# A change to a kernel

A Trainium2 kernel in raw Bass. Each change is traced through the code before it is run; then its result is given, and at the end why.

## The kernel

This version passes the check below. Parts that the changes do not touch are left out, as marked.

~~~python
from contextlib import ExitStack
import concourse.bass as bass
from concourse import mybir
ALU = mybir.AluOpType
ACT = mybir.ActivationFunctionType
AX = mybir.AxisListType
F32 = mybir.dt.float32
F32R = mybir.dt.float32r
BF16 = mybir.dt.bfloat16
I32 = mybir.dt.int32
P = 128
D = 512
KC = D // P
H = 8
HD = D // H
T = 125
# ... lines 17 to 19 left out
FAR = 1000000
GAP = -3.0e38
WS = D
SRC, DST, EW, RANKB = WS + H, WS + H + 1, WS + H + 2, WS + H + 3
ROW = RANKB + 1
FIELDS = ROW - WS
TDST, TDIAG, THIRD = range(3)
class Tile:
# ... lines 28 to 32 left out
    def buf(self, m=2):
        return self.c % m
    def use(self, m=2):
        return self.c // m if self.turn is None else self.turn * (self.unroll // m) + self.c // m
    def early(self, k):
        return self.turn is None and self.c < k
# ... lines 39 to 51 left out
def build(nc, x, src, dst, attr, ew, node_vec, ln_g, ln_b, wq, bq, wk, bk, wv, bv, w1, b1, w2, b2,
          w01, w11, gb1, w02, w12g, gb2, out):
    N = x.shape[0]
    E = src.shape[0]
    NT, ET = N // T, E // T
# ... lines 57 to 60 left out
    SCALE = HD ** -0.5
# ... lines 62 to 64 left out
    by_src = dram("by_src", (E, ROW), F32)
# ... lines 66 to 72 left out
    neigh = dram("neigh", (E, 2 * D), F32)
# ... lines 74 to 76 left out
    src_col = src.rearrange("(p t) -> p t", p=T)
    dst_col = dst.rearrange("(p t) -> p t", p=T)
    ew_col = ew.rearrange("(p t) -> p t", p=T)
    whole = ExitStack()
    def holder(stack):
        def sb(name, shape, dt=F32):
            return stack.enter_context(nc.sbuf_tensor(name, shape, dt))
        def ps(name, shape=(P, D)):
            return stack.enter_context(nc.psum_tensor(name, list(shape), F32))
        return sb, ps
    part_sems = []
    def sem(name):
        part_sems.append(nc.alloc_semaphore(name))
        return part_sems[-1]
# ... lines 91 to 94 left out
    def sems(name, n=2):
        return [sem(f"{name}_buf{i}") for i in range(n)]
# ... lines 97 to 116 left out
    whole.enter_context(nc.allow_non_contiguous_dma(reason="small columns"))
    with whole:
        sb, _ = holder(whole)
# ... lines 120 to 125 left out
        def edge_w(name):
            return [edge_weights.enter_context(nc.sbuf_tensor(f"{name}_{p}", [P, KC, D], F32R, side="right")) for p in ("hi", "lo")]
# ... lines 128 to 131 left out
        neigh_b = sb("neigh_b", [P, 2 * D])
        node_of = sb("node_of", [P, MID], I32)
        ones, before = sb("ones", [P, P]), sb("before", [P, P])
# ... lines 135 to 148 stand in the diff
            xh = [[sb(f"xh{j}_{b}", [T, D]) for b in range(2)] for j in range(2)]
            hi = [[sb(f"p_hi{j}_{b}", [P, KC, P], F32R) for b in range(2)] for j in range(2)]
            lo = [[sb(f"p_lo{j}_{b}", [P, KC, P], F32R) for b in range(2)] for j in range(2)]
            tp = [ps(f"p_tp{j}") for j in range(2)]
            got_x = [sems("got_xs", 4), sems("got_xd", 4)]
            sent_row = sems("sent_row", 4)
            p_place = sem("p_place")
            p_stats, p_aggr, p_dev, p_rec, p_xh = sem("p_stats"), sem("p_aggr"), sem("p_dev"), sem("p_rec"), sem("p_xh")
            p_t, p_hi, p_lo = sem("p_t"), sem("p_hi"), sem("p_lo")
            p_mm = [sem(f"p_mm_{n}") for n in "qkv"]
            p_q, p_k, p_v, p_qk, p_sc, p_row = sem("p_q"), sem("p_k"), sem("p_v"), sem("p_qk"), sem("p_sc"), sem("p_row")
            p_rank = [sem("p_rank_src"), sem("p_rank_dst")]
# ... lines 161 to 166 left out
            def project_gpsimd(pool, ahead):
                bound = {"N": pool.to_reg(N - 1), "E": pool.to_reg(E - 1)}
                def fetch(a):
                    b4, n = a.buf(4), a.use(4)
# ... lines 171 to 174 left out
                    for j in range(2):
                        alone(pool)
                        pool.indirect_dma_start(xg[j][b4][:, :], None, x,
                                                bass.IndirectOffsetOnAxis(ap=edge_i[:, j, a.t:a.t + 1], axis=0),
                                                bounds_check=bound["N"], oob_is_err=False).then_inc(got_x[j][b4], 16)
# ... lines 180 to 185 left out
                def send_row(a):
# ... lines 187 to 193 stand in the diff
                    at(fetch, a.later(4))
# ... lines 195 to 199 left out
                def send_places(first, end):
                    for t in range(first, end):
                        alone(pool)
                        pool.indirect_dma_start(order, bass.IndirectOffsetOnAxis(ap=place_i[:, t:t + 1], axis=0), node_i[:, t:t + 1], None,
# ... lines 204 to 251 left out
            def project_vector(dve, ahead):
                def stats(a):
# ... lines 254 to 260 stand in the diff
                        dve.wait_ge(p_stats, 2 * a.t + 1 + j)
                        alone(dve)
                        last = nc.vector.bn_aggr(mv[b][:, j, :], st[b][:, j, :])
                    last.then_inc(p_aggr, 1)
                def reciprocal(a):
                    b = a.buf()
                    dve.wait_ge(p_dev, a.t + 1)
                    nc.vector.reciprocal(rs[b][:, :, 1:2], rs[b][:, :, 0:1]).then_inc(p_rec, 1)
                def norm(a):
                    b, b4 = a.buf(), a.buf(4)
                    dve.wait_ge(p_rec, a.t + 1)
# ... lines 272 to 278 stand in the diff
                    b = a.buf()
                    dve.wait_ge(p_hi, a.t + 1)
                    for j in range(2):
                        last = nc.vector.tensor_tensor(lo[j][b][:, :, 0:T], chunks(tp[j][:, :]), hi[j][b][:, :, 0:T].bitcast(F32),
# ... lines 283 to 294 stand in the diff
                    dve.wait_ge(p_mm[0], a.t + 1)
                    if not a.early(2):
                        dve.wait_ge(p_qk, a.t - 1)
                    nc.vector.tensor_tensor(qs[b][:, :], qkv[0][b][0:T, :], q_bias[:, :], ALU.add).then_inc(p_q, 1)
                def k_rows(a):
                    b = a.buf()
                    dve.wait_ge(p_mm[1], a.t + 1)
                    nc.vector.tensor_tensor(ks[b][:, :], qkv[1][b][0:T, :], k_bias[:, :], ALU.add).then_inc(p_k, 1)
                def v_rows(a):
                    b = a.buf()
                    dve.wait_ge(p_mm[2], a.t + 1)
# ... lines 306 to 315 stand in the diff
                    nc.vector.tensor_reduce(score[b][:, :], qk[b][:, :].rearrange("p (h d) -> p h d", h=H), axis=AX.X, op=ALU.add)\
                        .then_inc(p_sc, 1)
# ... lines 318 to 324 stand in the diff
                    at(v_rows, a.later(-1))
# ... lines 326 to 340 left out
                    at(low, a.later(1))
                if ahead:
                    steps_ahead(norms, *ahead, ET, UN)
                    return
                place(Tile(None, 0, UN, ET))
                tiles(dve, step, ET, UN, after=1)
            def project_tensor(pe, ahead):
                def turn(a):
                    b = a.buf()
# ... lines 350 to 352 left out
                    for j in range(2):
                        last = transpose_tile(tp[j], xh[j][b], ident)
                    last.then_inc(p_t, 1)
                def project(a, n):
                    b = a.buf()
                    side, w, free = ((0, q_w, p_q), (1, k_w, p_k), (1, v_w, p_v))[n]
# ... lines 359 to 374 left out
            with ExitStack() as ph0:
# ... lines 376 to 380 left out
                number_c = sb0("number_c", [T, ET], I32)
# ... lines 382 to 386 left out
                ends_i, part_i = sb0("ends_i", [T, 2 * ET], I32), sb0("part_i", [T, 2 * ET], I32)
# ... lines 388 to 394 left out
                c_lane, c_end, c_one, c_count = (sem(f"c_{n}") for n in ("lane", "end", "one", "count"))
                c_f, c_run, c_tot, c_shift, c_off = (sem(f"c_{n}") for n in ("f", "run", "tot", "shift", "off"))
# ... lines 397 to 399 left out
                w_in, number_made = sems("w_in", 3), sems("number_made")
                small_in, rows_in, edge_in, norm_in = sem("small_in"), sem("rows_in"), sem("edge_in"), sem("norm_in")
                bias_in = sem("bias_in")
                made, ident0, ident1, eps_made = sem("made"), sem("ident0"), sem("ident1"), sem("eps_made")
                w_high, w_done, bias_mm, bias_done = sem("w_high"), sem("w_done"), sem("bias_mm"), sem("bias_done")
                keys_done, far_out = sem("keys_done"), sem("far_out")
                block = nc.Block()
# ... lines 407 to 414 stand in the diff
                        sp.dma_start(b[:, :], row_for_all(v)).then_inc(bias_in, 16)
                    sp.dma_start(edge_f[:, 2, :], ew_col).then_inc(small_in, 16)
# ... lines 417 to 424 left out
                def _(act):
# ... lines 426 to 432 left out
                    for i, w in enumerate((q_w, k_w, v_w)):
                        act.wait_ge(w_in[i], 16)
                        for k in range(KC):
                            last = nc.scalar.activation(w[0][:, k, :], stage[i][:, k, :], ACT.Copy, scale=gain[:, k:k + 1])
# ... lines 437 to 440 left out
                                act.dma_start(node_row[rows, :], row_for_all(dst)[rows, :]).then_inc(rows_in, 16)
# ... lines 442 to 447 stand in the diff
                    nc.gpsimd.iota(key_row[:, 0, :].bitcast(I32), [[1, E]], base=-CENTRE, channel_multiplier=0).then_inc(number_made[0], 1)
                    nc.gpsimd.iota(number_c[:, :], [[1, ET]], base=-CENTRE, channel_multiplier=ET).then_inc(made, 1)
                    nc.gpsimd.iota(far[:, :, :].rearrange("p t f -> p (t f)"), [[0, 4 * NT]], base=FAR, channel_multiplier=0).then_inc(made, 1)
# ... lines 451 to 454 left out
                    nc.gpsimd.affine_select(out=ident[:, :], in_=ident[:, :], compare_op=ALU.not_equal, fill=1.0,
                                            base=0, pattern=[[-1, P]], channel_multiplier=1).then_inc(ident1, 1)
                    pool.wait_ge(edge_in, 32)
                    project_gpsimd(pool, True)
                    pool.wait_ge(c_made, 4)
                    nc.gpsimd.affine_select(out=before[:, :], in_=before[:, :], compare_op=ALU.is_gt, fill=0.0,
                                            base=0, pattern=[[1, P]], channel_multiplier=-1).then_inc(c_made, 1)
                    nc.gpsimd.iota(key_row[:, 1, :].bitcast(I32), [[1, E]], base=-CENTRE, channel_multiplier=0).then_inc(number_made[1], 1)
                @block.vector
                def _(dve):
                    for i, v in enumerate((EPS, EPS / 4, EPS / 2.25)):
                        nc.vector.memset(eps[:, i:i + 1], v).then_inc(eps_made, 1)
                    def edge_ends():
                        dve.wait_ge(c_made, 2)
# ... lines 469 to 476 stand in the diff
                        dve.wait_ge(c_end, 4)
# ... lines 478 to 527 left out
                    def keys(j):
                        dve.wait_ge(number_made[j], 1)
                        nc.vector.scalar_tensor_tensor(key_row[:, j, :], node_row[:, :], float(E), key_row[:, j, :].bitcast(I32),
# ... lines 531 to 537 left out
                    dve.wait_ge(made, 2)
                    dve.wait_ge(rows_in, MOVED)
# ... lines 540 to 548 stand in the diff
                    bias(1)
                    project_vector(dve, (-3, 0))
                    dve.wait_ge(vec_in, 16)
                    nc.vector.tensor_copy(far[:, :, TDIAG].bitcast(F32), vec[:, :]).then_inc(vec_done, 1)
                    nc.vector.tensor_scalar(far[:, :, THIRD].bitcast(F32), vec[:, :], 1.0 / 3.0, None, ALU.mult).then_inc(vec_done, 1)
# ... lines 554 to 584 left out
                    project_tensor(pe, True)
            end_part()
# ... lines 587 to 593 stand in the diff
                qkv = [[ps1(f"p_{n}{b}") for b in range(d)] for n, d in zip("qkv", (2, 2, 1))]
                block = ph1.enter_context(nc.Block())
# ... lines 596 to 608 left out
        m_all = whole.enter_context(nc.sbuf_tensor("m_all", [P, ET, D], F32))
# ... lines 610 to 619 left out
        with ExitStack() as ph:
# ... lines 621 to 623 left out
            QT = 4
            NB = ET // QT
# ... lines 626 to 673 left out
            def _(pool):
# ... lines 675 to 678 left out
                nc.gpsimd.affine_select(out=turn0[:, :], in_=turn0[:, :], compare_op=ALU.not_equal, fill=1.0,
                                        base=-(T - 1), pattern=[[1, T]], channel_multiplier=4 * T).then_inc(s_turn, 1)
                pool.wait_ge(s_pos, 2)
                nc.gpsimd.affine_select(out=last_row[:, :], in_=last_row[:, :], compare_op=ALU.not_equal, fill=1.0,
                                        base=-(T - 1), pattern=[[0, 1]], channel_multiplier=1).then_inc(s_pos, 1)
# ... lines 684 to 809 left out
            def _(pe):
# ... lines 811 to 869 left out
                for t in range(ET):
                    nc.tensor.transpose(three[0:T, t * H:(t + 1) * H], run[0:H, t * T:(t + 1) * T], ident[0:H, 0:H])
                    last = nc.tensor.transpose(three[0:T, (ET + t) * H:(ET + t + 1) * H], gap[0:H, t * T:(t + 1) * T], ident[0:H, 0:H])
# ... lines 873 to 876 left out
        dcol = whole.enter_context(nc.sbuf_tensor("dcol", [TC, ET, 4], F32))
# ... lines 878 to 891 stand in the diff
            match = [sb(f"match{b}", [T, 2, T], F32R) for b in range(2)]
            KEYS = ET - 5
            key_row = m_all[0:T, KEYS:ET, :].rearrange("p t d -> p (t d)")[:, 0:E]
# ... lines 895 to 898 left out
            x1 = [sb(f"x1_{b}", [T, D]) for b in range(2)]
# ... lines 900 to 906 stand in the diff
            a_f, a_brow, a_dslot, a_look, a_src = sems("a_f", 5), sem("a_brow"), sem("a_dslot"), sem("a_look"), sem("a_src")
            a_w, a_w_hi, a_w_lo, a_wh, a_wl, a_tot_lo = sem("a_w"), sem("a_w_hi"), sem("a_w_lo"), sem("a_wh"), sem("a_wl"), sem("a_tot_lo")
            a_field, a_prep, a_order = sem("a_field"), sem("a_prep"), sem("a_order")
            (a_m, a_wv, a_sum, a_tot, a_val, a_tv, a_hv, a_lv, a_attn, a_u, a_y, a_st, a_ag, a_dev, a_rec, a_off,
             a_x1, a_tx, a_hx, a_lx, a_mmm, a_mcp, a_zmm, a_zcp, a_zero) = (
                sem(f"a_{n}") for n in ("m", "wv", "sum", "tot", "val", "tv", "hv", "lv", "attn", "u", "y", "st", "ag",
                                        "dev", "rec", "off", "x1", "tx", "hx", "lx", "mmm", "mcp", "zmm", "zcp", "zero"))
            UN = 4
            block = ph.enter_context(nc.Block())
# ... lines 916 to 950 left out
            @block.gpsimd
# ... lines 952 to 969 stand in the diff
                        pool.wait_ge(a_u, a.t - 2)
                        pool.wait_ge(a_x[b], 16 * a.use(3))
                    alone(pool)
                    pool.indirect_dma_start(xrow[b][:, :], None, x, bass.IndirectOffsetOnAxis(ap=node_src[:, a.t:a.t + 1], axis=0),
                                            bounds_check=bound["N"], oob_is_err=False).then_inc(a_x[b], 16)
                def fetch_fields(t):
                    pool.wait_ge(a_f[t % 5], 16 * (t // 5))
                    alone(pool)
                    pool.indirect_dma_start(fields_src[:, t, :], None, table_rows, bass.IndirectOffsetOnAxis(ap=node_src[:, t:t + 1], axis=0),
# ... lines 979 to 1058 left out
            def _(act):
# ... lines 1060 to 1079 left out
                def norm(a):
                    b = a.buf()
                    act.wait_ge(a_off, a.t + 1)
                    if not a.early(2):
                        act.wait_ge(a_tx, a.t - 1)
                        act.wait_ge(a_x1_out[b], MOVED * a.use())
                    nc.scalar.activation(x1[b][:, :], y[b][:, :], ACT.Identity, scale=rs[b][:, 1:2], bias=rs[b][:, 2:3]).then_inc(a_x1, 1)
                def high_x(a):
# ... lines 1088 to 1091 left out
                    nc.scalar.activation(hi_x[b][:, :, 0:T], chunks(tp_x[:, :]), ACT.Copy).then_inc(a_hx, 1)
                def keep_m(a):
                    act.wait_ge(a_mmm, a.t + 1)
                    act.wait_ge(a_f[a.buf(5)], 16 * a.use(5) + 16)
# ... lines 1096 to 1102 stand in the diff
                    act.wait_ge(a_zmm, a.t + 1)
                    if not a.early(2):
                        act.wait_ge(a_z_out[b], MOVED * a.use())
                    nc.scalar.activation(z[b][:, :], z_ps[0:T, :], ACT.Copy).then_inc(a_zcp, 1)
# ... lines 1107 to 1117 left out
            def _(dve):
# ... lines 1119 to 1141 left out
                def values(a):
# ... lines 1143 to 1145 left out
                    nc.vector.tensor_tensor(vals[b][:, :].rearrange("p (h d) -> p h d", h=H), sum_ps[b][0:T, :].rearrange("p (h d) -> p h d", h=H),
                                            rec_den[:, bass.ds(a.t, 1), :].rearrange("p o h -> p h o").to_broadcast([T, H, HD]),
# ... lines 1148 to 1153 left out
                def add(a):
                    b, n = a.buf(), a.use()
                    dve.wait_ge(a_attn, a.t + 1)
# ... lines 1157 to 1163 stand in the diff
                    nc.vector.bn_stats(st[b][:, :], y[b][:, :]).then_inc(a_st, 1)
                    dve.wait_ge(a_st, a.t + 1)
                    alone(dve)
                    nc.vector.bn_aggr(mv[b][:, :], st[b][:, :]).then_inc(a_ag, 1)
                def scale(a):
                    b = a.buf()
                    dve.wait_ge(a_dev, a.t + 1)
                    nc.vector.reciprocal(rs[b][:, 1:2], rs[b][:, 0:1]).then_inc(a_rec, 1)
                    dve.wait_ge(a_rec, a.t + 1)
                    nc.vector.tensor_scalar(rs[b][:, 2:3], mv[b][:, 0:1], rs[b][:, 1:2], -1.0, ALU.mult, ALU.mult).then_inc(a_off, 1)
# ... lines 1174 to 1240 left out
        sb, ps = holder(whole)
        NX, NS = 8, 3
        xs = [sb(f"n_xs{b}", [P, D]) for b in range(NX)]
        x1s = [sb(f"n_x1_{b}", [P, D]) for b in range(8)]
        st, mv, rs = ([[sb(f"n_{n}{j}_{b}", [P, s]) for b in range(2)] for j in range(2)]
# ... lines 1246 to 1248 left out
        s2 = [sb(f"n_s{b}", [P, D]) for b in range(NS)]
# ... lines 1250 to 1261 left out
        def rows_of(c):
            return min(P, REST - P * c)
        def share(first, end, i, steps):
            return range(first + (end - first) * i // steps, first + (end - first) * (i + 1) // steps)
        def uses(c, m, start=0):
            return (c - start) // m + 1 if c >= start else 0
# ... lines 1268 to 1270 left out
        def column(c, f):
            return fields[0:rows_of(c), c, f:f + 1]
# ... lines 1273 to 1317 left out
        def nodes_scalar(act, k):
# ... lines 1319 to 1352 left out
            def finish(c):
                m, b = rows_of(c), c % 2
                act.wait_ge(n_off2, c + 1)
                row = s2[c % NS][0:m, :]
# ... lines 1357 to 1363 left out
        def nodes_vector(dve, k):
# ... lines 1365 to 1407 left out
            def hidden2(c):
                m, row = rows_of(c), mm2[c % 2]
# ... lines 1410 to 1478 left out
        def sum_by_dst(first, k0, k1):
# ... lines 1480 to 1483 left out
            with ExitStack() as ph:
# ... lines 1485 to 1555 left out
                def _(dve):
                    def prepare(a):
                        b4 = a.buf(4)
# ... lines 1559 to 1601 left out
        end_part()
        with ExitStack() as ph:
# ... lines 1604 to 1610 stand in the diff
            out_ps = ps("h_out")
            h_nb, h_store = sems("h_nb", 4), sems("h_store")
            h_fill, h_t, h_hi, h_lo, h_mm, h_pre, h_z = (sem(f"h_{n}") for n in ("fill", "t", "hi", "lo", "mm", "pre", "z"))
            UN = 4
            block = ph.enter_context(nc.Block())
            @block.sync
            def _(sp):
                def step(a):
                    b = a.buf()
                    sp.wait_ge(h_z, a.t + 1)
                    for rows in PARTS:
                        sp.dma_start(z2_rows[bass.ds(a.t * T, T), :][rows, :], z[b][rows, :]).then_inc(h_store[b], 16)
# ... lines 1623 to 1628 left out
            def _(pool):
                bound = {"E": pool.to_reg(E - 1)}
                nodes = NodePool(pool)
                def fetch(a):
                    b4, n = a.buf(4), a.use(4)
# ... lines 1634 to 1637 left out
                    pool.indirect_dma_start(hnb[b4][:, :], None, neigh1, bass.IndirectOffsetOnAxis(ap=in_place[:, a.t:a.t + 1], axis=0),
                                            bounds_check=bound["E"], oob_is_err=False).then_inc(h_nb[b4], 16)
# ... lines 1640 to 1646 left out
            def _(act):
                def fill(a):
# ... lines 1649 to 1655 stand in the diff
                    if not a.early(2):
                        act.wait_ge(h_mm, a.t - 1)
                    nc.scalar.activation(hi[b][:, :, 0:T], chunks(tp[b][:, :]), ACT.Relu).then_inc(h_hi, 1)
                def keep(a):
                    b, n = a.buf(), a.use()
# ... lines 1661 to 1663 left out
                    nc.scalar.activation(z[b][:, :], out_ps[0:T, :], ACT.Copy).then_inc(h_z, 1)
# ... lines 1665 to 1673 left out
            def _(dve):
                def add(a):
                    b, b4, n = a.buf(), a.buf(4), a.use(4)
# ... lines 1677 to 1683 stand in the diff
                    dve.wait_ge(h_hi, a.t + 1)
                    nc.vector.scalar_tensor_tensor(lo[b][:, :, 0:T], chunks(tp[b][:, :]), 0.0, hi[b][:, :, 0:T].bitcast(F32),
# ... lines 1686 to 1717 left out
        with ExitStack() as ph:
            sb, ps = holder(ph)
# ... lines 1720 to 1729 stand in the diff
            def of_src(r):
                return r < ET
            def mid(r):
# ... lines 1733 to 1744 stand in the diff
            @block.sync
            def _(sp):
                def load(r):
                    m, b = height(r), r % 8
                    if r >= 8:
                        sp.wait_ge(r_s, r - 7)
                    if of_src(r):
                        for rows in PARTS:
                            sp.dma_start(x1r[b][rows, :], x1_src[T * r:T * r + T, :][rows, :]).then_inc(r_x1[b], 16)
                    else:
                        first = P * (r - ET)
                        sp.dma_start(x1r[b][0:m, :], x1_mid[first:first + m, :]).then_inc(r_x1[b], 16)
# ... lines 1757 to 1773 stand in the diff
                    pool.wait_ge(r_nb[r % NB], 16 * uses(r, NB))
                    if not of_src(r):
                        pool.wait_ge(r_m[r % 8], 16 * uses(r, 8, ET + (r - ET) % 8))
                    if r >= 2:
                        pool.wait_ge(r_t, r - 1)
# ... lines 1779 to 1788 stand in the diff
                    last(fetch_nb, k + 4)
                    last(send, k - 3)
            @block.scalar
            def _(act):
                def fill(r):
                    if r >= NB:
                        act.wait_ge(r_h2, r - NB + 1)
                    nc.scalar.activation(nb[r % NB][:, :], neigh_b[:, :], ACT.Copy).then_inc(r_fill, 1)
                def high(r):
                    m, b = height(r), r % 2
# ... lines 1799 to 1802 left out
                def deviation(r):
                    m, b = height(r), r % 2
# ... lines 1805 to 1807 left out
                    nc.scalar.activation(rs[1][b][0:m, 0:1], mv[1][b][0:m, 1:2], ACT.Sqrt, bias=eps[0:m, 2:3]).then_inc(r_dev, 1)
# ... lines 1809 to 1815 stand in the diff
                    last(fill, k + 5)
# ... lines 1817 to 1819 left out
            def _(dve):
                def low(r):
                    m, b = height(r), r % 2
# ... lines 1823 to 1825 left out
                def hidden(r):
                    m, row = height(r), mm[r % 4]
                    dve.wait_ge(r_mm, r + 1)
# ... lines 1829 to 1845 stand in the diff
                    alone(dve)
                    nc.vector.bn_aggr(mv[1][b][0:m, :], st[1][b][0:m, :]).then_inc(r_ag, 1)
                def scale(r):
                    m, b = height(r), r % 2
                    dve.wait_ge(r_dev, r + 1)
                    nc.vector.reciprocal(rs[1][b][0:m, 1:2], rs[1][b][0:m, 0:1]).then_inc(r_rec, 1)
                def offset(r):
                    m, b = height(r), r % 2
                    dve.wait_ge(r_rec, r + 1)
                    nc.vector.tensor_scalar(rs[1][b][0:m, 2:3], mv[1][b][0:m, 0:1], rs[1][b][0:m, 1:2], -1.0, ALU.mult, ALU.mult)\
                        .then_inc(r_off, 1)
                for b in range(NS):
                    dve.wait_ge(n_out[b], 16 * uses(FREE - 1, NS, b))
                for k in range(0, LAST + 4):
                    last(scale, k - 3)
                    last(hidden, k - 2)
                    last(offset, k - 3)
# ... lines 1863 to 1867 left out
            def _(pe):
                def turn(r):
# ... lines 1870 to 1872 left out
                    transpose_tile(tp[r % 4], h1[r % 2], ident, height(r)).then_inc(r_t, 1)
# ... lines 1874 to 1902 left out
~~~

## The check

Each version is built for the chip and then run in the instruction-level simulator with its race detector on. The run must end, and the outputs must be finite and agree with the reference within bounds. A version can fail by a data race, a semaphore race, a deadlock, NaN or inf, wrong values, a read of memory that it has not written, or a refusal by the build. The simulator fills memory that was never written with NaN and refuses most reads of bytes that still belong to an earlier tile.

## Change 1, to the kernel above

~~~diff
--- before.py
+++ after.py
@@ -135,14 +135,15 @@
         with ExitStack() as ph:
             sb, ps = holder(ph)
             q_bias, k_bias, v_bias = (sb(f"{n}_bias", [T, D]) for n in "qkv")
-            edge_i = sb("edge_i", [T, 2, ET], I32)
+            edge_i = sb("edge_i", [P, 2, ET], I32)
             edge_f = sb("edge_f", [T, 3, ET])
             attr_s = sb("attr_s", [T, ET, H])
             key_row = sb("key_row", [T, 2, E])
             key_col = sb("key_col", [T, 2, ET])
             sums = sb("sums", [T, 2, ET])
-            xg = [[sb(f"xg{j}_{b}", [T, D]) for b in range(4)] for j in range(2)]
-            rank_i = [sb(f"rank_i{b}", [T, 1], I32) for b in range(4)]
+            xg = [[sb(f"xg{j}_{b}", [P, D]) for b in range(4)] for j in range(2)]
+            rank_i = sb("rank_i", [P, ET], I32)
+            p_far = sem("p_far")
             st = [sb(f"st{b}", [T, 2, 6]) for b in range(2)]
             mv = [sb(f"mv{b}", [T, 2, 2]) for b in range(2)]
             rs = [sb(f"rs{b}", [T, 2, 2]) for b in range(2)]
@@ -187,7 +188,7 @@
                     b, b4 = a.buf(), a.buf(4)
                     pool.wait_ge(p_row, a.t + 1)
                     alone(pool)
-                    pool.indirect_dma_start(by_src, bass.IndirectOffsetOnAxis(ap=rank_i[b4][:, :], axis=0), row[b][:, :], None,
+                    pool.indirect_dma_start(by_src, bass.IndirectOffsetOnAxis(ap=rank_i[:, a.t:a.t + 1], axis=0), row[b][:, :], None,
                                             bounds_check=bound["E"], oob_is_err=False).then_inc(sent_row[b4], 16)
                 def step(a):
                     at(multiply, a.later(-1))
@@ -254,7 +255,7 @@
                     b, b4, n = a.buf(), a.buf(4), a.use(4)
                     for j in range(2):
                         dve.wait_ge(got_x[j][b4], 16 * n + 16)
-                        nc.vector.bn_stats(st[b][:, j, :], xg[j][b4][:, :]).then_inc(p_stats, 1)
+                        nc.vector.bn_stats(st[b][:, j, :], xg[j][b4][0:T, :]).then_inc(p_stats, 1)
                 def moments(a):
                     b = a.buf()
                     for j in range(2):
@@ -272,7 +273,7 @@
                     if not a.early(2):
                         dve.wait_ge(p_t, a.t - 1)
                     for j in range(2):
-                        last = nc.vector.tensor_scalar(xh[j][b][:, :], xg[j][b4][:, :], mv[b][:, j, 0:1], rs[b][:, j, 1:2],
+                        last = nc.vector.tensor_scalar(xh[j][b][:, :], xg[j][b4][0:T, :], mv[b][:, j, 0:1], rs[b][:, j, 1:2],
                                                        ALU.subtract, ALU.mult)
                     last.then_inc(p_xh, 1)
                 def low(a):
@@ -283,12 +284,8 @@
                                                        ALU.subtract)
                     last.then_inc(p_lo, 1)
                 def place(a):
-                    b4, n = a.buf(4), a.use(4)
                     dve.wait_ge(p_rank[0], a.t + 1)
-                    if not a.early(4):
-                        dve.wait_ge(p_row, a.t - 3)
-                        dve.wait_ge(sent_row[b4], 16 * n)
-                    nc.vector.tensor_scalar(rank_i[b4][:, :], sums[:, 0, bass.ds(a.t, 1)], float(E - 1), 0.5, ALU.add, ALU.mult)\
+                    nc.vector.tensor_scalar(rank_i[0:T, a.t:a.t + 1], sums[:, 0, bass.ds(a.t, 1)], float(E - 1), 0.5, ALU.add, ALU.mult)\
                         .then_inc(p_place, 1)
                 def q_rows(a):
                     b = a.buf()
@@ -306,10 +303,10 @@
                     if not a.early(2):
                         o = a.later(-2)
                         dve.wait_ge(sent_row[o.buf(4)], 16 * o.use(4) + 16)
-                    nc.vector.tensor_tensor(row[b][:, 0:D], qkv[2][0][0:T, :], v_bias[:, :], ALU.add).then_inc(p_v, 1)
+                    nc.vector.tensor_tensor(row[b][0:T, 0:D], qkv[2][0][0:T, :], v_bias[:, :], ALU.add).then_inc(p_v, 1)
                     dve.wait_ge(p_rank[1], a.t + 1)
-                    nc.vector.tensor_scalar(row[b][:, RANKB:RANKB + 1], sums[:, 1, bass.ds(a.t, 1)], float(E - 1), 0.5, ALU.add, ALU.mult)
-                    nc.vector.tensor_copy(row[b][:, SRC:EW + 1], edge_f[:, :, bass.ds(a.t, 1)].rearrange("p j o -> p (j o)"))
+                    nc.vector.tensor_scalar(row[b][0:T, RANKB:RANKB + 1], sums[:, 1, bass.ds(a.t, 1)], float(E - 1), 0.5, ALU.add, ALU.mult)
+                    nc.vector.tensor_copy(row[b][0:T, SRC:EW + 1], edge_f[:, :, bass.ds(a.t, 1)].rearrange("p j o -> p (j o)"))
                 def scores(a):
                     b = a.buf()
                     dve.wait_ge(p_qk, a.t + 1)
@@ -318,7 +315,7 @@
                 def weigh(a):
                     b = a.buf()
                     dve.wait_ge(p_sc, a.t + 1)
-                    nc.vector.scalar_tensor_tensor(row[b][:, WS:WS + H], score[b][:, :], SCALE,
+                    nc.vector.scalar_tensor_tensor(row[b][0:T, WS:WS + H], score[b][:, :], SCALE,
                                                    attr_s[:, bass.ds(a.t, 1), :].rearrange("p o h -> p (o h)"),
                                                    ALU.mult, ALU.mult).then_inc(p_row, 1)
                 def step(a):
@@ -407,8 +404,9 @@
                 block = ph0.enter_context(block)
                 @block.sync
                 def _(sp):
-                    sp.dma_start(edge_i[:, 0, :], src_col).then_inc(edge_in, 16)
-                    sp.dma_start(edge_i[:, 1, :], dst_col).then_inc(edge_in, 16)
+                    sp.wait_ge(p_far, 2)
+                    sp.dma_start(edge_i[0:T, 0, :], src_col).then_inc(edge_in, 16)
+                    sp.dma_start(edge_i[0:T, 1, :], dst_col).then_inc(edge_in, 16)
                     for i, w in enumerate((wq, wk, wv)):
                         sp.dma_start(stage[i][:, :, :], weight_rows(w)).then_inc(w_in[i], 16)
                     for b, v in ((q_bias, bq), (k_bias, bk), (v_bias, bv)):
@@ -442,6 +440,8 @@
                     project_scalar(act, (-3, 0))
                 @block.gpsimd
                 def _(pool):
+                    nc.gpsimd.iota(edge_i[:, :, :].rearrange("p j t -> p (j t)"), [[0, 2 * ET]], base=FAR, channel_multiplier=0).then_inc(p_far, 1)
+                    nc.gpsimd.iota(rank_i[:, :], [[0, ET]], base=FAR, channel_multiplier=0).then_inc(p_far, 1)
                     nc.gpsimd.iota(node_i[:, :], [[P, NC]], base=0, channel_multiplier=1).then_inc(c_made, 1)
                     nc.gpsimd.iota(lane_i[:, :], [[1, P]], base=0, channel_multiplier=0).then_inc(c_made, 1)
                     nc.gpsimd.memset(ident[:, :], 0.0).then_inc(ident0, 1)
@@ -469,8 +469,8 @@
                         dve.wait_ge(edge_in, 32)
                         nc.vector.tensor_copy(lane[:, :], lane_i[:, :]).then_inc(c_lane, 1)
                         nc.vector.tensor_scalar(valid[:, :], node_i[:, :], float(N), None, ALU.is_lt).then_inc(c_lane, 1)
-                        nc.vector.tensor_scalar(part_i[:, :], edge_i[:, :, :].rearrange("p j t -> p (j t)"), P - 1, None, ALU.bitwise_and).then_inc(c_end, 1)
-                        nc.vector.tensor_scalar(ends_i[:, :], edge_i[:, :, :].rearrange("p j t -> p (j t)"), 7, None, ALU.logical_shift_right).then_inc(c_end, 1)
+                        nc.vector.tensor_scalar(part_i[:, :], edge_i[0:T, :, :].rearrange("p j t -> p (j t)"), P - 1, None, ALU.bitwise_and).then_inc(c_end, 1)
+                        nc.vector.tensor_scalar(ends_i[:, :], edge_i[0:T, :, :].rearrange("p j t -> p (j t)"), 7, None, ALU.logical_shift_right).then_inc(c_end, 1)
                         dve.wait_ge(c_end, 2)
                         nc.vector.tensor_copy(end_lane[:, :], part_i[:, :]).then_inc(c_end, 1)
                         nc.vector.tensor_copy(end_col[:, :], ends_i[:, :]).then_inc(c_end, 1)
@@ -540,9 +540,9 @@
                     keys(0)
                     dve.wait_ge(edge_in, 32)
                     for j in range(2):
-                        nc.vector.scalar_tensor_tensor(key_col[:, j, :], edge_i[:, j, :], float(E), number_c[:, :],
+                        nc.vector.scalar_tensor_tensor(key_col[:, j, :], edge_i[0:T, j, :], float(E), number_c[:, :],
                                                        ALU.mult, ALU.add)
-                        nc.vector.tensor_copy(edge_f[:, j, :], edge_i[:, j, :])
+                        nc.vector.tensor_copy(edge_f[:, j, :], edge_i[0:T, j, :])
                     low_part(1)
                     low_part(2)
                     bias(0)
@@ -587,7 +587,7 @@
             part_sems.extend(project_sems)
             with ExitStack() as ph1:
                 sb1, ps1 = holder(ph1)
-                row = [sb1(f"row{b}", [T, ROW]) for b in range(2)]
+                row = [sb1(f"row{b}", [P, ROW]) for b in range(2)]
                 qs, ks, qk = ([sb1(f"{n}{b}", [T, D]) for b in range(2)] for n in ("qs", "ks", "qk"))
                 score = [sb1(f"score{b}", [T, H]) for b in range(2)]
                 waste = sb1("waste", [T, 2, E], BF16)
@@ -878,14 +878,14 @@
         dkey = whole.enter_context(nc.sbuf_tensor("dkey", [TC, ET], F32))
         dnext = whole.enter_context(nc.sbuf_tensor("dnext", [TC, ET], F32))
         dplace = whole.enter_context(nc.sbuf_tensor("dplace", [TC, 3, ET], I32))
-        in_place = whole.enter_context(nc.sbuf_tensor("in_place", [T, ET], I32))
-        node_src = whole.enter_context(nc.sbuf_tensor("node_src", [T, ET], I32))
-        fields_src = whole.enter_context(nc.sbuf_tensor("fields_src", [T, ET, 4], I32))
+        in_place = whole.enter_context(nc.sbuf_tensor("in_place", [P, ET], I32))
+        node_src = whole.enter_context(nc.sbuf_tensor("node_src", [P, ET], I32))
+        fields_src = whole.enter_context(nc.sbuf_tensor("fields_src", [P, ET, 4], I32))
         fields = whole.enter_context(nc.sbuf_tensor("node_fields", [P, MID, 4], I32))
         with ExitStack() as ph:
             sb, ps = holder(ph)
             vrow = [sb(f"vrow{b}", [T, D]) for b in range(2)]
-            xrow = [sb(f"xrow{b}", [T, D]) for b in range(3)]
+            xrow = [sb(f"xrow{b}", [P, D]) for b in range(3)]
             wvs = [sb(f"wvs{b}", [T, D]) for b in range(2)]
             wv_hi, wv_lo, total_hi, total_lo = ([sb(f"{n}{b}", [T, D], F32R) for b in range(2)]
                                                 for n in ("wv_hi", "wv_lo", "total_hi", "total_lo"))
@@ -900,7 +900,7 @@
             z = [sb(f"z{b}", [T, D]) for b in range(2)]
             st, mv, rs = ([sb(f"a_{n}{b}", [T, s]) for b in range(2)] for n, s in (("st", 6), ("mv", 2), ("rs", 3)))
             later_w = sb("later_w", [P, 2, D])
-            src_f, fill_f, node4 = sb("src_f", [T, ET]), sb("fill_f", [T, ET]), sb("node4", [T, ET], I32)
+            src_f, fill_f, node4 = sb("src_f", [T, ET]), sb("fill_f", [T, ET]), sb("node4", [P, ET], I32)
             sum_ps = [ps(f"a_sum{b}") for b in range(2)]
             tp_v, tp_x, attn_ps, m_ps, z_ps = (ps(f"a_{n}") for n in ("tp_v", "tp_x", "attn_ps", "m_ps", "z_ps"))
             a_v, a_x, a_x1_out, a_z_out = sems("a_v"), sems("a_x", 3), sems("a_x1_out"), sems("a_z_out")
@@ -952,18 +952,22 @@
             def _(pool):
                 bound = {"table": pool.to_reg(4 * N - 1), "E": pool.to_reg(E - 1), "N": pool.to_reg(N - 1)}
                 def find_nodes():
+                    nc.gpsimd.iota(node_src[:, :], [[0, ET]], base=FAR, channel_multiplier=0).then_inc(a_src, 1)
+                    nc.gpsimd.iota(in_place[:, :], [[0, ET]], base=FAR, channel_multiplier=0).then_inc(a_src, 1)
+                    nc.gpsimd.iota(node4[:, :], [[0, ET]], base=8 * FAR, channel_multiplier=0).then_inc(a_src, 1)
+                    pool.wait_ge(a_src, 3)
                     pool.wait_ge(s_fill, 16 * ET)
                     nc.gpsimd.tensor_copy(fill_f[:, :], filler[:, :]).then_inc(a_src, 1)
-                    pool.wait_ge(a_src, 1)
+                    pool.wait_ge(a_src, 4)
                     nc.gpsimd.tensor_tensor(src_f[:, :], near[:, :, SRC - WS], fill_f[:, :], ALU.subtract).then_inc(a_src, 1)
-                    pool.wait_ge(a_src, 2)
+                    pool.wait_ge(a_src, 5)
                     nc.gpsimd.tensor_tensor(src_f[:, :], src_f[:, :], end_f[:, :], ALU.mult).then_inc(a_src, 1)
-                    pool.wait_ge(a_src, 3)
+                    pool.wait_ge(a_src, 6)
                     nc.gpsimd.tensor_tensor(src_f[:, :], src_f[:, :], fill_f[:, :], ALU.add).then_inc(a_src, 1)
-                    pool.wait_ge(a_src, 4)
-                    nc.gpsimd.tensor_copy(node_src[:, :], src_f[:, :]).then_inc(a_src, 1)
-                    nc.gpsimd.tensor_scalar(node4[:, :], src_f[:, :], 4.0, float(TDST), ALU.mult, ALU.add).then_inc(a_src, 1)
-                    pool.wait_ge(a_src, 6)
+                    pool.wait_ge(a_src, 7)
+                    nc.gpsimd.tensor_copy(node_src[0:T, :], src_f[:, :]).then_inc(a_src, 1)
+                    nc.gpsimd.tensor_scalar(node4[0:T, :], src_f[:, :], 4.0, float(TDST), ALU.mult, ALU.add).then_inc(a_src, 1)
+                    pool.wait_ge(a_src, 9)
                 def fetch_x(a):
                     b = a.buf(3)
                     if not a.early(3):
@@ -1096,7 +1100,7 @@
                     if a.t >= KEYS:
                         act.wait_ge(a_m, min((a.t - KEYS + 1) * D // T + 1, ET))
                     nc.scalar.activation(m_all[0:T, bass.ds(a.t, 1), :].rearrange("p o d -> p (o d)"), m_ps[0:T, :], ACT.Copy,
-                                         scale=fields_src[:, a.t, TDIAG:TDIAG + 1].bitcast(F32))\
+                                         scale=fields_src[0:T, a.t, TDIAG:TDIAG + 1].bitcast(F32))\
                         .then_inc(a_mcp, 1)
                 def keep_z(a):
                     b = a.buf()
@@ -1157,7 +1161,7 @@
                     dve.wait_ge(a_x[a.buf(3)], 16 * a.use(3) + 16)
                     if not a.early(2):
                         dve.wait_ge(a_x1, a.t - 1)
-                    nc.vector.scalar_tensor_tensor(u[b][:, :], attn_ps[0:T, :], 0.5, xrow[a.buf(3)][:, :], ALU.mult, ALU.add).then_inc(a_u, 1)
+                    nc.vector.scalar_tensor_tensor(u[b][:, :], attn_ps[0:T, :], 0.5, xrow[a.buf(3)][0:T, :], ALU.mult, ALU.add).then_inc(a_u, 1)
                     dve.wait_ge(a_u, a.t + 1)
                     nc.vector.tensor_tensor(y[b][:, :], u[b][:, :], half_c[0:T, :], ALU.add).then_inc(a_y, 1)
                     dve.wait_ge(a_y, a.t + 1)
@@ -1604,7 +1608,7 @@
             sb, ps = holder(ph)
             hi = [sb(f"h_hi{b}", [P, KC, P], F32R) for b in range(2)]
             lo = [sb(f"h_lo{b}", [P, KC, P], F32R) for b in range(2)]
-            hnb = [sb(f"h_nb{b}", [T, D]) for b in range(4)]
+            hnb = [sb(f"h_nb{b}", [P, D]) for b in range(4)]
             pre = [sb(f"h_pre{b}", [T, D]) for b in range(2)]
             z = [sb(f"h_z{b}", [T, D]) for b in range(2)]
             tp = [ps(f"h_tp{b}") for b in range(2)]
@@ -1649,7 +1653,7 @@
                     b4 = a.buf(4)
                     if not a.early(4):
                         act.wait_ge(h_pre, a.t - 3)
-                    nc.scalar.activation(hnb[b4][:, :], neigh_b[0:T, 0:D], ACT.Copy).then_inc(h_fill, 1)
+                    nc.scalar.activation(hnb[b4][0:T, :], neigh_b[0:T, 0:D], ACT.Copy).then_inc(h_fill, 1)
                 def high(a):
                     b = a.buf()
                     act.wait_ge(h_t, a.t + 1)
@@ -1677,7 +1681,7 @@
                     dve.wait_ge(h_nb[b4], 16 * n + 16)
                     if not a.early(2):
                         dve.wait_ge(h_t, a.t - 1)
-                    nc.vector.tensor_tensor(pre[b][:, :], m_all[0:T, bass.ds(a.t, 1), :].rearrange("p o d -> p (o d)"), hnb[b4][:, :], ALU.add)\
+                    nc.vector.tensor_tensor(pre[b][:, :], m_all[0:T, bass.ds(a.t, 1), :].rearrange("p o d -> p (o d)"), hnb[b4][0:T, :], ALU.add)\
                         .then_inc(h_pre, 1)
                 def low(a):
                     b = a.buf()
@@ -1720,10 +1724,12 @@
             NB = 7
             LAST = ET + MID - FREE
             nb = [sb(f"nb{b}", [P, 2 * D]) for b in range(NB)]
+            NO = 6
+            rows_out = s2 + [sb(f"r_s{b}", [P, D]) for b in range(NS, NO)]
             tp = [tp1, tp2] + [ps(f"r_tp{b}") for b in range(2)]
             mm = [mm1, mm2[0], mm2[1], ps("r_mm")]
             x1r, mr = xs, x1s
-            r_x1, r_m, r_nb, r_out = sems("r_x1", 8), sems("r_m", 8), sems("r_nb", NB), sems("r_out", NS)
+            r_x1, r_m, r_nb, r_out = sems("r_x1", 8), sems("r_m", 8), sems("r_nb", NB), sems("r_out", NO)
             (r_fill, r_h, r_t, r_hi, r_lo, r_mm, r_h2, r_s, r_st, r_ag, r_dev, r_rec, r_off, r_res) = (
                 sem(f"r_{n}") for n in ("fill", "h", "t", "hi", "lo", "mm", "h2", "s", "st", "ag", "dev", "rec", "off", "res"))
             block = ph.enter_context(nc.Block())
@@ -1733,12 +1739,14 @@
                 return FREE + r - ET
             def height(r):
                 return T if of_src(r) else rows_of(mid(r))
+            def listed(r):
+                return P if of_src(r) else rows_of(mid(r))
             def nodes_at(r):
                 return node_src[:, r:r + 1] if of_src(r) else node_of[0:height(r), mid(r):mid(r) + 1]
             def slots_at(r):
                 return in_place[:, r:r + 1] if of_src(r) else column(mid(r), TDST)
             def third(r):
-                return (fields_src[:, r, THIRD:THIRD + 1] if of_src(r) else column(mid(r), THIRD)).bitcast(F32)
+                return (fields_src[0:T, r, THIRD:THIRD + 1] if of_src(r) else column(mid(r), THIRD)).bitcast(F32)
             def last(part, r):
                 if 0 <= r < LAST:
                     part(r)
@@ -1757,17 +1765,18 @@
                         sp.dma_start(mr[b][0:m, :], m_mid[first:first + m, :]).then_inc(r_m[b], 16)
                 for r in range(LAST):
                     load(r)
+                for b in range(NO):
+                    sp.wait_ge(r_out[b], 16 * uses(LAST - 1, NO, b))
                 for b in range(NS):
-                    sp.wait_ge(r_out[b], 16 * uses(LAST - 1, NS, b))
                     sp.wait_ge(n_out[b], 16 * uses(FREE - 1, NS, b))
             @block.gpsimd
             def _(pool):
                 bound = {"N": pool.to_reg(N - 1), "E": pool.to_reg(E - 1)}
                 def fetch_nb(r):
-                    m, b = height(r), r % NB
+                    b = r % NB
                     pool.wait_ge(r_fill, r + 1)
                     alone(pool)
-                    pool.indirect_dma_start(nb[b][0:m, :], None, neigh, bass.IndirectOffsetOnAxis(ap=slots_at(r), axis=0),
+                    pool.indirect_dma_start(nb[b][0:listed(r), :], None, neigh, bass.IndirectOffsetOnAxis(ap=slots_at(r), axis=0),
                                             bounds_check=bound["E"], oob_is_err=False).then_inc(r_nb[b], 16)
                 def add(r):
                     m, b = height(r), r % 2
@@ -1779,10 +1788,10 @@
                     rows = m_all[0:T, r, :] if of_src(r) else mr[r % 8][0:m, :]
                     nc.gpsimd.tensor_tensor(h1[b][0:m, :], rows, nb[r % NB][0:m, 0:D], ALU.add).then_inc(r_h, 1)
                 def send(r):
-                    m, b = height(r), r % NS
+                    b = r % NO
                     pool.wait_ge(r_res, r + 1)
                     alone(pool)
-                    pool.indirect_dma_start(out, bass.IndirectOffsetOnAxis(ap=nodes_at(r), axis=0), s2[b][0:m, :], None,
+                    pool.indirect_dma_start(out, bass.IndirectOffsetOnAxis(ap=nodes_at(r), axis=0), rows_out[b][0:listed(r), :], None,
                                             bounds_check=bound["N"], oob_is_err=False).then_inc(r_out[b], 16)
                 for k in range(-4, LAST + 4):
                     last(add, k + 1)
@@ -1809,7 +1818,7 @@
                 def finish(r):
                     m, b = height(r), r % 2
                     act.wait_ge(r_off, r + 1)
-                    row = s2[r % NS][0:m, :]
+                    row = rows_out[r % NO][0:m, :]
                     nc.scalar.activation(row, row, ACT.Identity, scale=rs[1][b][0:m, 1:2], bias=rs[1][b][0:m, 2:3]).then_inc(r_res, 1)
                 for k in range(-5, LAST + 4):
                     last(high, k)
@@ -1829,17 +1838,17 @@
                     nc.vector.scalar_tensor_tensor(row[0:m, :], row[0:m, :], third(r), nb[r % NB][0:m, D:2 * D], ALU.mult, ALU.add)\
                         .then_inc(r_h2, 1)
                 def total(r):
-                    m, b = height(r), r % NS
+                    m, b = height(r), r % NO
                     dve.wait_ge(r_h2, r + 1)
                     dve.wait_ge(r_x1[r % 8], (MOVED * uses(r, 8) if of_src(r) else
                                               MOVED * uses(ET - 1, 8, r % 8) + 16 * uses(r, 8, ET + (r - ET) % 8)))
-                    if r >= NS:
-                        dve.wait_ge(r_out[b], 16 * (r // NS))
-                    nc.vector.scalar_tensor_tensor(s2[b][0:m, :], mm[r % 4][0:m, :], 0.0, x1r[r % 8][0:m, :], ALU.max, ALU.add).then_inc(r_s, 1)
+                    if r >= NO:
+                        dve.wait_ge(r_out[b], 16 * (r // NO))
+                    nc.vector.scalar_tensor_tensor(rows_out[b][0:m, :], mm[r % 4][0:m, :], 0.0, x1r[r % 8][0:m, :], ALU.max, ALU.add).then_inc(r_s, 1)
                 def stats(r):
                     m, b = height(r), r % 2
                     dve.wait_ge(r_s, r + 1)
-                    nc.vector.bn_stats(st[1][b][0:m, :], s2[r % NS][0:m, :]).then_inc(r_st, 1)
+                    nc.vector.bn_stats(st[1][b][0:m, :], rows_out[r % NO][0:m, :]).then_inc(r_st, 1)
                 def moments(r):
                     m, b = height(r), r % 2
                     dve.wait_ge(r_st, r + 1)
~~~

### Trace

1. The hunks in order.
 - Allocations: `edge_i` goes to `[P, 2, ET]`, `xg` to `[P, D]`; four `rank_i` tiles become one `[P, ET]`; `p_far` is new.
 - `send_row`: the index column becomes `rank_i[:, a.t:a.t + 1]`.
 - `stats`, `norm`: read `xg[..][0:T, :]`.
 - `place`: loses the waits on `p_row` and `sent_row`, writes `rank_i[0:T, a.t]`.
 - `v_rows`, `weigh`: write `row[b][0:T, ...]`.
 - Sync: waits `p_far` 2, then loads `edge_i[0:T]`.
 - GpSimd: two new iotas of FAR.
 - Vector: reads `edge_i[0:T]` in `edge_ends` and the keys.
 - `row` goes to `[P, ROW]`; `in_place`, `node_src`, `fields_src`, `xrow`, `node4`, `hnb` also go to P partitions.
 - `find_nodes`: three iotas, with `a_src` thresholds raised by 3.
 - `keep_m`, `add`, the h-part `fill` and its `add`: take `0:T`.
 - Last part: `NO = 6`, `rows_out`, six `r_out`, `listed(r)`, and the users of `s2` move to `rows_out`.

2. The intent concerns the indirect transfers. A 125-row list becomes a 128-row list whose last three entries are out of bounds. For x the bound is N-1; for `by_src` and `neigh` it is E-1; for the table it is 4N-1. Are FAR and 8*FAR above all of them? `key_row` must fit E into `m_all[0:T, KEYS:ET, :]`, which is 5*512 = 2560 columns, so E is at most 2560 and E-1 is far below 1000000. N is not printed, but the passing `far` uses the same FAR for the absent slots. 8000000 against 4N-1 has the ratio of 1000000 against N/2. `oob_is_err=False` stands on every printed transfer. As byte offsets, 1000000 times 2096 for `by_src` is 2.096e9, below 2^31. For `neigh` it is 4.096e9, a product that TDST fillers of FAR already reach through `column(mid(r), TDST)`.

3. `edge_i` ordering. The iota covers partitions 0 to 127, and the Sync DMA then overwrites 0 to 124. Could the DMA land first? `sp.wait_ge(p_far, 2)` needs both iotas complete, and only those two increment `p_far`. Both iotas are the first printed GpSimd instructions and wait for nothing, so Sync cannot hang. GpSimd then does `pool.wait_ge(edge_in, 32)` before `project_gpsimd`, so `fetch` sees 125 edge ends and three FARs. The Vector reads also follow `edge_in` 32. The Trainium skill warns that consecutive Pool instructions are not a barrier among the cores; here the chain through Sync supplies the completion.

4. `rank_i`: does `place` race with the iota? With `ahead` set, `project_vector` does `steps_ahead(...)` and returns before `place(Tile(None, 0, UN, ET))`. So `place` runs in the ph1 block, after the ph0 block and `end_part()`. Sync's wait on `p_far` 2 in ph0 also fixes the iota's completion before that block ends.

5. Removed waits in `place`. They guarded reuse of `rank_i[t % 4]`: at t = 4, slot 0 had to be sent. Now t = 4 writes column 4 and no column is written twice. Did those waits protect anything else? `row` is protected by `v_rows`: at t = 2 it waits `sent_row[0]` 16, at t = 5 it waits `sent_row[3]` 16, at t = 6 it waits `sent_row[0]` 32. The send of t needs `p_row` t+1, which follows that `v_rows`, so the send of t-2 has landed. Hence t-4 has landed too, and one `sent_row` semaphore never has two transfers in flight. `send_row` still waits `p_row` t+1, from an instruction later in Vector order than `place(t)`, as before. The increment of `p_place` is unchanged.

6. Is `rank_i[0:T, a.t:a.t + 1]` a legal slice on Vector, where other lines use `bass.ds`? `fetch` slices `edge_i[:, j, a.t:a.t + 1]` with the same kind of tile. The body of `tiles` is left out. `keep_m` compares `a.t >= KEYS` in Python, which points to integers there. Vector writing int32 from an fp32 source is the operation that stood before.

7. Operands of `row`, `xg`, `xrow`, `hnb`. Every printed compute access takes `0:T`: `bn_stats`, `tensor_scalar`, `v_rows` (three writes), `weigh`, `add`, the h-part `fill` and its `add`. Gathers with FAR leave partitions 125 to 127 unwritten, and no printed compute instruction reads them.

8. The scatter source is different. `row[b][:, :]` is 128 partitions, and 125 to 127 of `row` are never written. Does `send_row` read them? The list entries there are FAR from the iota, the bound is E-1, and out-of-bounds entries are dropped, so no such value reaches `by_src`. Whether the simulator touches the source of a dropped row is not stated; the Trainium skill does not say. If it copies only admitted rows, NaN goes nowhere. If it examines the whole source pattern, this is the first failure, as a read of unwritten memory. The risk stays open.

9. `find_nodes`. Three iotas raise `a_src` to 3 and `wait 3` follows. Then come the copy (4), subtract (5), multiply (6), add (7), and the two conversions (8, 9). Waits are 4, 5, 6, 7 and 9, each equal to the total issued so far. The iota on 128 partitions completes before `node_src[0:T]` and `node4[0:T]` overwrite it. The iotas write integers into I32 SBUF tiles, legal for GpSimd. Could another engine wait for the old 6? No printed line does; the omitted lines cannot be checked.

10. `in_place` rows 125 to 127 hold FAR from an iota before `wait 3`. The writer of its first 125 rows is in left-out lines. `node4` widened with 8*FAR fits a gather whose last three rows are dropped and leave FAR standing. `fields_src[:, t, :]` and `node_src[:, t:t + 1]` are now both 128 tall, so their counts agree. `keep_m` and `third` read `0:T` beside T-row data.

11. Last part. `listed(r)` is 128 for r < ET, and `slots_at`, `nodes_at` give 128 entries there; for middle tiles all are `rows_of(mid(r))`. `fill` writes all of `nb[r % NB]`. `total` at r = 6 waits `r_out[0]` 16, at r = 7 `r_out[1]` 16, at r = 12 `r_out[0]` 32: one increment of 16 for each earlier use. Buffers 0 to 2 are `s2`, whose earlier sends are covered by Vector's `n_out` waits at the start. Buffers 3 to 5 are new. `stats`, `finish` and `send` all index by `r % NO`, so none was left on NS. Sync's end waits cover six `r_out` and the three `n_out` separately.

12. Scatter of `rows_out` at r = 3, 4, 5 reads unwritten rows 125 to 127, with FAR in `node_src`: the same question as step 8. Buffers 0 to 2 hold rows left from the earlier node tiles. At a middle tile `total` writes 0:m and `send` reads 0:m, so nothing stale is admitted.

13. Space: a T-row tile already reserves its bytes on every partition, so raising it to P costs nothing. `rank_i` grows by tens of bytes. `r_s3` to `r_s5` add 3*2048 = 6144 bytes per partition in the last part; the total there cannot be formed because allocations are left out. Four semaphores are added, three of them in the last part.

14. Weighing: the orders traced close, the counts agree, and FAR is dropped by each printed bound. The riskiest new access is `row[b][:, :]` as scatter source with three unwritten partitions. It closes through `bounds_check=bound["E"], oob_is_err=False` with FAR in `rank_i`, provided dropped rows are not examined. Next come the unseen space total and unseen `a_src` users. The forecast is a pass, with an unwritten read as the chief alternative.

Verdict before the run: it passes the check (chance of passing: 71 in 100).

### Result

The version read memory that it had not written, or went out of bounds.

~~~text
RuntimeError: Attempt to read data for sbuf tensor row0 (id: 89) accessed memory that's potentially conflicting with
  - stage0 (line 83, 
~~~

## Why change 1 failed

Another version passed the same check. Against the failing version:

~~~diff
--- before.py
+++ after.py
@@ -143,7 +143,7 @@
             sums = sb("sums", [T, 2, ET])
             xg = [[sb(f"xg{j}_{b}", [P, D]) for b in range(4)] for j in range(2)]
             rank_i = sb("rank_i", [P, ET], I32)
-            p_far = sem("p_far")
+            p_far, p_blank = sem("p_far"), sem("p_blank")
             st = [sb(f"st{b}", [T, 2, 6]) for b in range(2)]
             mv = [sb(f"mv{b}", [T, 2, 2]) for b in range(2)]
             rs = [sb(f"rs{b}", [T, 2, 2]) for b in range(2)]
@@ -339,7 +339,10 @@
                 if ahead:
                     steps_ahead(norms, *ahead, ET, UN)
                     return
+                for b in range(2):
+                    nc.vector.memset(row[b][96:P, :], 0.0).then_inc(p_blank, 1)
                 place(Tile(None, 0, UN, ET))
+                dve.wait_ge(p_blank, 2)
                 tiles(dve, step, ET, UN, after=1)
             def project_tensor(pe, ahead):
                 def turn(a):
@@ -1729,6 +1732,7 @@
             tp = [tp1, tp2] + [ps(f"r_tp{b}") for b in range(2)]
             mm = [mm1, mm2[0], mm2[1], ps("r_mm")]
             x1r, mr = xs, x1s
+            r_blank = sem("r_blank")
             r_x1, r_m, r_nb, r_out = sems("r_x1", 8), sems("r_m", 8), sems("r_nb", NB), sems("r_out", NO)
             (r_fill, r_h, r_t, r_hi, r_lo, r_mm, r_h2, r_s, r_st, r_ag, r_dev, r_rec, r_off, r_res) = (
                 sem(f"r_{n}") for n in ("fill", "h", "t", "hi", "lo", "mm", "h2", "s", "st", "ag", "dev", "rec", "off", "res"))
@@ -1865,6 +1869,9 @@
                         .then_inc(r_off, 1)
                 for b in range(NS):
                     dve.wait_ge(n_out[b], 16 * uses(FREE - 1, NS, b))
+                for b in range(NS, NO):
+                    nc.vector.memset(rows_out[b][96:P, :], 0.0).then_inc(r_blank, 1)
+                dve.wait_ge(r_blank, NO - NS)
                 for k in range(0, LAST + 4):
                     last(scale, k - 3)
                     last(hidden, k - 2)
~~~

The scatter in `send_row` takes `row[b][:, :]` as its source, and the change made `row` `[P, ROW]`. Every printed writer of it stops at T = 125: `row[b][0:T, 0:D]`, `row[b][0:T, RANKB:RANKB + 1]`, `row[b][0:T, SRC:EW + 1]`, `row[b][0:T, WS:WS + H]`. Partitions 125 to 127 of `row0` therefore have no writer. The tile is allocated in ph1, and its bytes were `stage0`'s, the weight staging of ph0. The checker refuses a read of bytes that still belong to an earlier tile, and the message names exactly `row0` and `stage0`. The message names no instruction, but the scatter is the only printed read that covers those partitions, and with them written the check passes.

The FAR entries stop the three rows from being stored; they do not stop the source operand from being checked. That rule comes from the message and the stated check.

The repair's `nc.vector.memset(row[b][96:P, :], 0.0)` with `dve.wait_ge(p_blank, 2)` gives those partitions a writer before `v_rows` fills 96 to 124. The `r_blank` memsets do the same for the new `r_s` tiles. They satisfy the check; the rows were to be dropped anyway. Harm on a chip is unclear, though no printed use stores a dropped row.

The trace in hindsight. Step 8 reached the place: "125 to 127 of `row` are never written". It then left open whether the source is examined, and step 14 let the pass rest on "provided dropped rows are not examined". That proviso was assumed. The check's own text, a refusal of a read of bytes that still belong to an earlier tile, together with `row[b][:, :]` and four writers ending at `0:T`, pointed to a refusal.

Step 8 also spoke only of unwritten memory and NaN. `row` is allocated in ph1 after ph0 ended, so an earlier tile's claim on the bytes was the nearer danger.

Step 12 is right that r = 3, 4, 5 read unwritten rows in the new buffers, a second place of the same fault; the passing version covers it with the `r_blank` memsets. Its remark that buffers 0 to 2 hold earlier rows fits those memsets starting at `NS`.

Step 13's counts stand: `p_far` and `r_out`'s three more make four semaphores, and `rank_i` goes from four 4-byte columns to `ET` of them.

To carry over. When an indirect scatter's SBUF source is widened past the rows that compute writes, find a writer for every added partition, even where out-of-bounds indices drop those rows, because this checker reads the whole source operand.
